# A change to a kernel

A Trainium2 kernel in Tile. Each change is traced through the code before it is run; then its result is given, and at the end why.

## The inputs

From the reference program:

~~~python
kernel_name = 'mk_adaln_ffn_d1_seqx_r2_fff9f0'
~~~

The reference program's inputs, by name, type and shape:

~~~text
x: float32 [4, 1024, 512]
cond_256: float32 [4, 128]
L0_cond_q_right: float32 [4, 128]
L0_cond_spectral_gate: float32 [1, 1, 1, 128]
L0_ffn_gate_w: float32 [8, 512]
L0_ffn_fc1_w: float32 [8, 2048, 512]
L0_ffn_fc1_b: float32 [8, 1, 2048]
L0_ffn_fc2_w: float32 [8, 2048, 512]
L0_ffn_fc2_b: float32 [8, 1, 512]
~~~

## The kernel

This version passes the check below. Parts that the changes do not touch are left out, as marked.

~~~python
from contextlib import ExitStack
import concourse.bass as bass
import concourse.tile as tile
from concourse import mybir
from concourse.ap import dram_disjoint_views
from concourse.masks import make_identity, make_upper_triangular
from concourse._compat import with_exitstack
F32 = mybir.dt.float32
BF16 = mybir.dt.bfloat16
F16 = mybir.dt.float16
I32 = mybir.dt.int32
AF = mybir.ActivationFunctionType
ALU = mybir.AluOpType
AX = mybir.AxisListType
PSUM = bass.MemoryType.PSUM
P = 128
D = 512
NJ = 4
E = 8
K = 2
H = 2048
N = 4096
NT = N // P
CAP = K * (N // E)
NS = E * CAP // P
HALF = 512
PER = HALF // P
NG = 4
HG = H // NG
HB = HG // 2
NHC = H // P
DB = D // 2
EPS = 1e-8
CW = 32
QT = P // CW
SIGN_L = ((1, -1, -1, -1), (1, 1, -1, 1), (1, 1, 1, -1), (1, -1, 1, 1))
SIGN_R = ((1, 1, 1, 1), (-1, 1, -1, 1), (-1, 1, 1, -1), (-1, -1, 1, 1))
# ... lines 38 to 50 left out
):
    nc = tc.nc
    V = nc.vector
    const = ctx.enter_context(tc.tile_pool(name="const", bufs=1))
    wpool = ctx.enter_context(tc.tile_pool(name="wpool", bufs=2))
    wsum = ctx.enter_context(tc.tile_pool(name="wsum", bufs=1))
    dram = ctx.enter_context(tc.tile_pool(name="dram", bufs=1, space=bass.MemoryType.DRAM))
    choice = dram.tile([N, 4], F32, name="choice")
    q_sb = const.tile([P, 33 + NJ * E], F32, name="q_sb")
    gw_sb = q_sb[:, 33:].rearrange("p (i e) -> p i e", e=E)
    b1_sb = const.tile([P, E, NHC], F32, name="b1_sb")
    nc.sync.dma_start(q_sb, small)
    nc.scalar.dma_start(b1_sb, b1)
    ident = const.tile([P, P], F32, name="ident")
    picked = const.tile([P, NT, 4], F32, name="picked")
    M = const.tile([P, NJ, NJ], F32, name="M")
    slot_tok = const.tile([P, NS], I32, name="slot_tok")
    slot_add = const.tile([P, NS], I32, name="slot_add")
    slot_cho = const.tile([P, NS], I32, name="slot_cho")
    def load_w1(k):
        e, g = divmod(k, NG)
        w = wpool.tile([P, 2, 2, 2, HB], F32, tag="w1", name=f"w1_{k}")
        nc.sync.dma_start(w, w1[e, g])
        return w
    def load_w2(k):
        e, g = divmod(k, NG)
        w = wpool.tile([P, 2, 2, D], F32, tag="w2", name=f"w2_{k}")
        nc.sync.dma_start(
            w, w2[e, g * HG : (g + 1) * HG, :].rearrange("(a c p) d -> p a c d", p=P, c=2)
        )
        return w
    def sums(pool, tag, k, shape, b11, b12, b21, b22, minus=False):
        t = [pool.tile(shape, F32, tag=f"{tag}{i}", name=f"{tag}{i}_{k}") for i in range(4)]
        G = nc.gpsimd
        steps = [
            lambda: G.tensor_tensor(t[0], b12, b11, ALU.subtract),
            lambda: G.tensor_tensor(t[1], b22, t[0], ALU.subtract),
            lambda: G.tensor_tensor(t[2], *((b12, b22) if minus else (b22, b12)), ALU.subtract),
            lambda: G.tensor_tensor(t[3], b21, t[1], ALU.subtract),
        ]
        return [b11, b21, b22, t[3], t[0], t[1], t[2]], steps
    def left1(k, w):
        s = [wsum.tile([P, 2, HB], F32, tag=f"s{i}", name=f"s{i}_{k}") for i in range(4)]
        G = nc.gpsimd
        steps = [
            lambda: G.tensor_tensor(s[0], w[:, 1, 0], w[:, 1, 1], ALU.add),
            lambda: G.tensor_tensor(s[1], s[0], w[:, 0, 0], ALU.subtract),
            lambda: G.tensor_tensor(s[2], w[:, 0, 0], w[:, 1, 0], ALU.subtract),
            lambda: G.tensor_tensor(s[3], w[:, 0, 1], s[1], ALU.subtract),
        ]
        return [w[:, 0, 0], w[:, 0, 1], s[3], w[:, 1, 1], s[0], s[1], s[2]], steps
    HS = HALF // 2
    def left_sub(k, n, block, tag=None):
        G = nc.gpsimd
        t = wsum.tile([P, 4, P], F32, tag=f"sub{tag or n}", name=f"sub{n}_{k}")
        def b(m, c):
            return block[:, c, m * P : (m + 1) * P]
        steps = [
            lambda: G.tensor_tensor(t[:, 0], b(1, 0), b(1, 1), ALU.add),
            lambda: G.tensor_tensor(t[:, 1], t[:, 0], b(0, 0), ALU.subtract),
            lambda: G.tensor_tensor(t[:, 2], b(0, 0), b(1, 0), ALU.subtract),
            lambda: G.tensor_tensor(t[:, 3], b(0, 1), t[:, 1], ALU.subtract),
        ]
        return [b(0, 0), b(0, 1), t[:, 3], b(1, 1), t[:, 0], t[:, 1], t[:, 2]], steps
    def right_sub(pool, e, n, block):
        t = pool.tile([P, 4, HS], F32, tag=f"xsub{n}", name=f"xsub{n}_{e}")
        def b(c, h):
            return block[:, c, h * HS : (h + 1) * HS]
        steps = [
            lambda: V.tensor_tensor(t[:, 0], b(0, 1), b(0, 0), ALU.subtract),
            lambda: V.tensor_tensor(t[:, 1], b(1, 1), t[:, 0], ALU.subtract),
            lambda: V.tensor_tensor(t[:, 2], b(1, 1), b(0, 1), ALU.subtract),
            lambda: V.tensor_tensor(t[:, 3], b(1, 0), t[:, 1], ALU.subtract),
        ]
        return [b(0, 0), b(1, 0), b(1, 1), t[:, 3], t[:, 0], t[:, 1], t[:, 2]], steps
    def right2(k, w):
        return sums(
            wsum,
            "t",
            k,
            [P, 2, DB],
            w[:, 0, :, :DB],
            w[:, 0, :, DB:],
            w[:, 1, :, :DB],
            w[:, 1, :, DB:],
            minus=True,
        )
    KE = K * E
    TG = 16
    GROUPS = NT // TG
    TC = 8
    BIG = 1.5 * 2.0**23
    PT = CAP // P
    WIDE = 40.0
    with ExitStack() as rctx:
        rctx.enter_context(tc.manual_schedule())
        rp = rctx.enter_context(tc.tile_pool(name="rp", bufs=1))
        xp = rctx.enter_context(tc.tile_pool(name="xp", bufs=GROUPS * NJ))
        gp = rctx.enter_context(tc.tile_pool(name="gp", bufs=2))
        oh = rctx.enter_context(tc.tile_pool(name="oh", bufs=2))
        rps = rctx.enter_context(tc.tile_pool(name="rps", bufs=2, space=PSUM))
        tps = rctx.enter_context(tc.tile_pool(name="tps", bufs=1, space=PSUM))
        def bank(pool, tag, n=""):
            return pool.tile([P, 512], F32, tag=tag, name=f"{tag}{n}")
        xb = {}
        for g in range(GROUPS):
            for j in range(NJ):
                xb[g, j] = xp.tile([P, QT, TG * CW], F32, tag="xb", name=f"xb{g}_{j}")
                nc.sync.dma_start(xb[g, j], xt[g, j])
        w1_next, w2_next = load_w1(0), load_w2(0)
        sign = rp.tile([P, 2, NJ, NJ], F32, name="sign")
# ... lines 162 to 167 left out
        eps = rp.tile([P, 1], F32, name="eps")
        V.memset(eps, EPS)
        PK = 2
        Gw = rp.tile([P, PK, NJ, CW], F32, name="Gw")
        V.memset(Gw, 0.0)
        make_identity(nc, ident)
        upper = rp.tile([P, P], BF16, name="upper")
        make_upper_triangular(nc, upper, 1.0, diag=False)
        ones = rp.tile([P, P], BF16, name="ones")
        nc.gpsimd.memset(ones, 1.0)
        def iota(shape, pattern, base, mult, name):
            i = rp.tile(shape, I32, name=name + "_i")
            nc.gpsimd.iota(i, pattern=pattern, base=base, channel_multiplier=mult)
            return i
        MID = N // 2
        TILES = [P, E, PT]
# ... lines 184 to 195 left out
        SUM = 4
        PAD = TG - SUM
        cnt = [
            [rp.tile([P, PAD + TG + 1, KE], BF16, name=f"cnt{g}_{i}") for i in range(3)]
# ... lines 200 to 205 left out
        ss = rp.tile([P, 2], F32, name="ss")
        sq = rp.tile([P, 2, NJ], F32, name="sq")
        for s in range(2):
            nc.scalar.activation(sq[:, s], q4[:, s, 0, :], AF.Square, accum_out=ss[:, s : s + 1])
        rt = rp.tile([P, 2], F32, name="rt")
        nc.scalar.activation(rt, ss, AF.Sqrt, bias=eps)
        LR = rp.tile([P, 2, NJ, NJ], F32, name="LR")
        V.tensor_tensor(LR, q4, sign, ALU.mult)
        CUBE = [P, NJ, NJ, NJ]
        prod = rp.tile(CUBE, F32, name="prod")
# ... lines 216 to 222 left out
        GC = [P, NJ, E, NJ]
        gprod = rp.tile(GC, F32, name="gprod")
# ... lines 225 to 230 left out
        G = rp.tile([P, NJ, E], F32, name="G")
        V.tensor_reduce(G, gprod, AX.X, ALU.add)
        rr = rp.tile([P, 2], F32, name="rr")
        V.reciprocal(rr, rt)
        rt2 = rp.tile([P, 2], F32, name="rt2")
# ... lines 236 to 238 left out
        norm = rp.tile([P, 1], F32, name="norm")
# ... lines 240 to 243 left out
        rev = rp.tile([P, E], F32, name="rev")
        V.tensor_copy(rev, rev_i)
        mid = (P - 1) / 2
        lane = rp.tile([P, P, TC, K], F16, name="lane")
        tile_no = rp.tile([P, E, PT, TC, K], F16, name="tile_no")
        for k in range(K):
            lane_f = rp.tile([P, P], F32, name=f"lane_f{k}")
# ... lines 251 to 258 left out
            tile_f = rp.tile(TILES, F32, name=f"tile_f{k}")
# ... lines 260 to 266 left out
        tok_f = rp.tile([P, NT], F32, name="tok_f")
        V.tensor_copy(tok_f, tok_i)
        tok_no = rp.tile([P, NT, K], F16, name="tok_no")
        V.tensor_copy(tok_no, tok_f.unsqueeze(2).to_broadcast([P, NT, K]))
        place = rp.tile([P, PT], F32, name="place")
# ... lines 272 to 275 left out
        second = rp.tile([P, NT], F32, name="second")
        rank_first = rp.tile([P, NT, K], F32, name="rank_first")
        tok_ps = bank(tps, "tok_ps")[:, : K * NS].rearrange("p (k s) -> p k s", k=K)
        BK = TG // PK
# ... lines 280 to 293 left out
        def turned(g):
            t = gp.tile([P, BK, CW], F32, tag="lt", name=f"lts{g}")
            V.transpose(t.rearrange("p t w -> p (t w)"), lt_ps[g])
            lg[g] = t[:, :, : PK * E].rearrange("p b (s e) -> p s b e", s=PK)
        def choose(g):
            ts = slice(g * TG, (g + 1) * TG)
            mask = cnt[g][0][:, PAD : PAD + TG].rearrange("p t (k e) -> p t k e", k=K)
            def over_e(a):
                return a.unsqueeze(2).to_broadcast(T8)
            mx = gp.tile([P, TG], F32, tag="mx", name=f"mx{g}")
            V.tensor_reduce(mx.rearrange("p (s b) -> p s b", s=PK), lg[g], AX.X, ALU.max)
            d = gp.tile(T8, F32, tag="d", name=f"d{g}")
# ... lines 306 to 313 left out
            ex = gp.tile(T8, F32, tag="ex", name=f"ex{g}")
            nc.scalar.activation(ex, d, AF.Exp)
            q = gp.tile(T8, F32, tag="q", name=f"q{g}")
            V.scalar_tensor_tensor(q, d, 0.0, revb, ALU.is_equal, ALU.mult)
            for k in range(K):
# ... lines 319 to 321 left out
                if k == 0:
                    V.scalar_tensor_tensor(ex, mask[:, :, 0, :], -2.0, ex, ALU.mult, ALU.add)
                    V.tensor_reduce(second[:, ts], ex, AX.X, ALU.max)
                    q = gp.tile(T8, F32, tag="q", name=f"q1{g}")
# ... lines 326 to 352 left out
        def places(g):
            each = [P, TG, K]
            r = gp.tile([P, TG, KE], F32, tag="r", name=f"r{g}")
# ... lines 356 to 358 left out
            loc = gp.tile(each, F32, tag="loc", name=f"loc{g}")
            V.tensor_reduce(loc, r.rearrange("p t (k e) -> p t k e", k=K), AX.X, ALU.add)
            h = gp.tile(each, F32, tag="h", name=f"h{g}")
            V.tensor_scalar(h, loc, 1.0 / P, BIG, ALU.mult, ALU.add)
            V.tensor_scalar(h, h, BIG, None, ALU.subtract)
            lo = gp.tile(each, F16, tag="lo", name=f"lo{g}")
            hi = gp.tile(each, F16, tag="hi", name=f"hi{g}")
# ... lines 366 to 370 left out
        A, W = {}, {}
        def one_hots(g, c, hi, lo, parts=1, by_tile=True):
# ... lines 373 to 377 left out
            B = oh.tile(of_tile, F16, tag="B", name=f"B{g}_{c}")
            W[g, c] = oh.tile(of_tile, F16, tag="W", name=f"W{g}_{c}")
            A[g, c] = oh.tile([P, P, TC * K], F16, tag="A", name=f"A{g}_{c}")
# ... lines 381 to 399 left out
        def tokens(g, c):
            for t in range(TC):
                for k in range(K):
                    nc.tensor.matmul(
                        tok_ps[:, k, :],
                        lhsT=A[g, c][:, :, t * K + k],
                        rhs=W[g, c][:, :, t * K + k],
                        start=g == 0 and c == 0 and t == 0 and k == 0,
                        stop=g == GROUPS - 1 and c == TG // TC - 1 and t == TC - 1,
                        skip_group_check=True,
                    )
        last = GROUPS - 1
# ... lines 412 to 426 left out
        total = rp.tile([P, KE], F32, name="total")
# ... lines 428 to 431 left out
        SE = [P, E, PT]
        placed = place.unsqueeze(1).to_broadcast(SE)
        left = [rp.tile(SE, F32, name=f"left{k}") for k in range(K)]
        has = rp.tile([P, K, E, PT], F32, name="has")
        any_ = rp.tile(SE, F32, name="any")
        has0 = has[:, 0]
        def of_e(k):
            return total[:, k * E : (k + 1) * E].unsqueeze(2).to_broadcast(SE)
        Q = nc.gpsimd
        Q.tensor_tensor(left[0], of_e(0), placed, ALU.subtract)
        Q.tensor_scalar(has0, left[0], 0.5, None, ALU.is_ge)
        Q.tensor_scalar(has[:, 1], has0, -1.0, 1.0, ALU.mult, ALU.add)
# ... lines 444 to 453 left out
        tok = rp.tile([P, K, NS], F32, name="tok")
        V.tensor_tensor(tok, tok_ps, has.rearrange("p k e s -> p k (e s)"), ALU.mult)
        tokf = rp.tile([P, NS], F32, name="tokf")
# ... lines 457 to 459 left out
        den = rp.tile([P, NT], F32, name="den")
# ... lines 461 to 464 left out
        t = rp.tile([P, NS], F32, name="t")
        V.tensor_scalar(t, tokf, -(P - 1) / 2, 1.0 / P, ALU.add, ALU.mult)
        V.tensor_scalar(t, t, BIG, None, ALU.add)
        V.tensor_scalar(t, t, BIG, None, ALU.subtract)
        u = rp.tile([P, NS], F32, name="u")
        V.scalar_tensor_tensor(u, t, -float(P), tokf, ALU.mult, ALU.add)
        V.scalar_tensor_tensor(u, u, float(NT), t, ALU.mult, ALU.add)
        V.tensor_copy(slot_cho, u)
    hp = ctx.enter_context(tc.tile_pool(name="hp", bufs=1))
    xdp = ctx.enter_context(tc.tile_pool(name="xdp", bufs=2))
    xtp = ctx.enter_context(tc.tile_pool(name="xtp", bufs=1))
    xgp = ctx.enter_context(tc.tile_pool(name="xgp", bufs=1))
    op = ctx.enter_context(tc.tile_pool(name="op", bufs=1))
    ap = ctx.enter_context(tc.tile_pool(name="ap", bufs=1))
    sp = ctx.enter_context(tc.tile_pool(name="sp", bufs=2))
    ps_x = ctx.enter_context(tc.tile_pool(name="ps_x", bufs=1, space=PSUM))
    ps_1 = ctx.enter_context(tc.tile_pool(name="ps_1", bufs=4, space=PSUM))
    ps_2 = ctx.enter_context(tc.tile_pool(name="ps_2", bufs=3, space=PSUM))
    SLOTS = CAP // P
    LEFT, RIGHT = slice(0, DB), slice(DB, D)
    STORED = (0, 1, 4, 5, 2, 3, 6, 7)
    NK = E * NG
    LAG = 2
    slots_of = [xgp.tile([P, PER, D], F32, name=f"rows{half}") for half in range(2)]
    def gather(e, st, src, at):
        t = slots_of[at // PER][:, at % PER]
        s = e * SLOTS + st
        nc.gpsimd.indirect_dma_start(
            out=t,
            out_offset=None,
            in_=src,
            in_offset=bass.IndirectOffsetOnAxis(ap=slot_tok[:, s : s + 1], axis=0),
        )
        return t
    def bank1(name):
        return ps_1.tile([P, HALF], F32, tag="p1", name=name)
    beside = [hp.tile([P, 4, 2, HALF], F32, name=f"beside{i}") for i in range(2)]
    unused = [hp.tile([P, 2, HALF], F32, name=f"hidden{i}") for i in range(3)]
    stored, turned_of = {}, {}
    out_of = dram_disjoint_views(out, SLOTS)
    class Rows:
        def __init__(self, e):
            self.e = e
            self.c = sp.tile([P, SLOTS, 4], F32, tag="c", name=f"c_{e}")
            self.w = sp.tile([P, SLOTS], F32, tag="w", name=f"w_{e}")
            self.rows = [None] * SLOTS
        def gather_choice(self, st):
            s = self.e * SLOTS + st
            nc.gpsimd.indirect_dma_start(
                out=self.c[:, st, :],
                out_offset=None,
                in_=choice,
                in_offset=bass.IndirectOffsetOnAxis(ap=slot_cho[:, s : s + 1], axis=0),
            )
        def gather_rows(self, st):
            assert self.e == E - 1 or STORED.index(st) in turned_of[self.e + 1]
            self.rows[st] = gather(self.e, st, out, STORED.index(st))
        def weights(self):
            mine = sp.tile([P, SLOTS, K], F32, tag="mine", name=f"mine_{self.e}")
            V.tensor_scalar(mine, self.c[:, :, K:], float(E - self.e), None, ALU.is_equal)
            V.tensor_tensor(mine, mine, self.c[:, :, :K], ALU.mult)
            V.tensor_reduce(self.w, mine, AX.X, ALU.add)
        def weigh(self, st, acc, columns=slice(0, D)):
            r = self.rows[st][:, columns]
            V.scalar_tensor_tensor(r, acc, self.w[:, st : st + 1], r, ALU.mult, ALU.add)
        def scatter(self, st):
            s = self.e * SLOTS + st
            stored.setdefault(self.e, set()).add(st)
            nc.gpsimd.indirect_dma_start(
                out=out_of[st],
                out_offset=bass.IndirectOffsetOnAxis(ap=slot_add[:, s : s + 1], axis=0),
                in_=self.rows[st],
                in_offset=None,
                bounds_check=N - 1,
                oob_is_err=False,
            )
        def store(self, st, acc):
            if self.e == E - 1:
                self.weigh(st, acc)
                self.scatter(st)
                return
            nc.scalar.activation(acc, acc, AF.Copy, scale=self.w[:, st : st + 1])
            r = self.rows[st]
            nc.gpsimd.tensor_tensor(r, acc, r, ALU.add)
            self.scatter(st)
    class Slots:
        def __init__(self, e):
            self.e = e
            self.a = xdp.tile([P, NJ, HALF], F32, tag="xa", name=f"xa_{e}")
            self.c = xtp.tile([P, 2, HALF], F32, tag="xc", name=f"xc_{e}")
            self.b = xdp.tile([P, 2, HALF], F32, tag="xb", name=f"xb_{e}")
            self.rotated = 0
        def gather(self, half):
            for st in range(half * PER, (half + 1) * PER):
                gather(self.e, st, x, st)
        def gather_ahead(self, t, half, st):
            s = self.e * SLOTS + half * PER + st
            nc.gpsimd.indirect_dma_start(
                out=t,
                out_offset=None,
                in_=xq,
                in_offset=bass.IndirectOffsetOnAxis(ap=slot_tok[:, s : s + 1], axis=0),
            )
        def exchange(self, t, half, at, b):
            assert self.e == 1 or all(
                STORED[half * PER + st] in stored[self.e - 2] for st in range(at, at + t.shape[1])
            )
            for q in range(QT):
                nc.sync.dma_start(
                    slots_of[half][
                        q * CW : (q + 1) * CW, at : at + t.shape[1], b * P : (b + 1) * P
                    ],
                    t[b * CW : (b + 1) * CW, :, q * P : (q + 1) * P],
                )
        def arrive(self, half, part):
            n = PER if half == 0 else 2
            t = self.a if half == 0 else self.b
            at = part // 2 * n
            if part % 2 == 0:
                return [
                    lambda st=st: self.gather_ahead(t[:, st], half, at + st) for st in range(n)
                ]
            return [lambda b=b: self.exchange(t, half, at, b) for b in range(QT)]
        def turn_squares(self, half, j, t):
            V.transpose(
                t.rearrange("p (a w) -> p a w", w=CW),
                slots_of[half].rearrange("p s (q j w) -> p j (s q) w", q=QT, j=NJ)[:, j],
            )
            if j == NJ - 1:
                for st in range(PER):
                    turned_of.setdefault(self.e, set()).add(half * PER + st)
        def steps(self, half):
            bank = {}
            def squares(j):
                bank[j] = self.bank(half, j, ps_x, "xps")
                self.turn_squares(half, j, bank[j])
            for j in range(NJ):
                yield lambda j=j: squares(j)
                if j == 0:
                    yield lambda: [self.add(half, i, 0, bank[0]) for i in range(2)]
                    yield lambda: [self.add(half, i, 0, bank[0]) for i in range(2, NJ)]
                    continue
                for i in range(NJ):
                    yield lambda i=i, j=j: self.add(half, i, j, bank[j])
        def of(self, half, i):
            return self.a[:, i] if half == 0 else (self.c[:, i] if i < 2 else self.b[:, i - 2])
        def bank(self, half, j, pool, tag):
            return pool.tile([P, HALF], F32, tag=tag, name=f"xps_{self.e}_{half}_{j}")
        def transpose(self, half, j, st, t):
            nc.tensor.transpose(
                t[:, st * P : (st + 1) * P], slots_of[half][:, st, j * P : (j + 1) * P], ident
            )
        def add(self, half, i, j, t):
            self.rotated += i == NJ - 1
            self.weighted(self.of(half, i), i, j, t)
        def weighted(self, to, i, j, t):
            if j == 0:
                nc.scalar.activation(to, t, AF.Copy, scale=M[:, i, 0:1])
            else:
                V.scalar_tensor_tensor(to, t, M[:, i, j : j + 1], to, ALU.mult, ALU.add)
        def factors(self):
            return sums(
                xtp,
                "x",
                self.e,
                [P, 2, HALF],
                self.a[:, :2],
                self.c,
                self.a[:, 2:],
                self.b,
            )
    now = [0, 0]
    background = []
    fetches = []
    def turn(n=1):
        for _ in range(n):
            if background:
                background.pop(0)()
        if fetches:
            fetches.pop(0)()
    def product2(out, st0, factors, n, first, tiles=range(2)):
        for m in tiles:
            for c in range(2):
                nc.tensor.matmul(
                    out[m] if isinstance(out, list) else out[:, m],
                    lhsT=factors[0][n][:, c, (st0 + m) * P : (st0 + m + 1) * P],
                    rhs=factors[1][n][:, c, :],
                    start=first and c == 0 and (m == 0 or isinstance(out, list)),
                    stop=c == 1,
                    skip_group_check=True,
                )
        if st0 + 2 == PER and 1 in tiles and n in (2, 4, 5):
            unused.append(factors[0][n])
            if n == 2 and waiting:
                background.insert(0, waiting.pop())
    waiting = []
    def chain(k):
        h11, h22, h21, r12 = (beside[k % 2][:, i] for i in range(4))
        s1, s2 = unused.pop(0), unused.pop(0)
        hidden[k] = [h11, h21, None, h22, s1, s2, r12]
        def last():
            hidden[k][2] = s4 = unused.pop(0)
            V.tensor_tensor(s4, h21, s2, ALU.subtract)
        background[:0] = [
            lambda: V.scalar_tensor_tensor(s1, r12, 0.0, h22, ALU.max, ALU.add),
            lambda: V.tensor_tensor(s2, s1, h11, ALU.subtract),
            lambda: V.scalar_tensor_tensor(r12, r12, 0.0, h11, ALU.max, ALU.subtract),
        ]
        (waiting if k else background).append(last)
    hidden = {}
    def relu(h):
        nc.scalar.activation(h, h, AF.Relu)
    def within(out, subs, n, i, first=False):
        nc.tensor.matmul(
            out,
            lhsT=subs[0][n][i],
            rhs=subs[1][n][i],
            start=first,
            stop=True,
            skip_group_check=True,
        )
    def layer1(k, factors, subs):
        e, g = divmod(k, NG)
        lo, hi = (b1_sb[:, e, g * 4 + 2 * a : g * 4 + 2 * a + 2] for a in range(2))
        h = beside[k % 2]
        h11, h22, h21, r12 = (h[:, i] for i in range(4))
        A, B = slice(0, HS), slice(HS, HALF)
        a = [bank1(f"a{m}_{k}") for m in range(2)]
        def half(out, m, n, first):
            for c in range(2):
                nc.tensor.matmul(
                    out,
                    lhsT=factors[0][n][:, c, m * P : (m + 1) * P],
                    rhs=factors[1][n][:, c, :],
                    start=first and c == 0,
                    stop=c == 1,
                    skip_group_check=True,
                )
        for m in range(2):
            half(a[m], m, 0, True)
            nc.scalar.activation(h11[:, m], a[m], AF.Identity, bias=lo[:, m : m + 1])
            if m == 1:
                nc.scalar.activation(r12[:, m], a[m], AF.Identity, bias=lo[:, m : m + 1])
                nc.scalar.activation(h21[:, m], a[m], AF.Identity, bias=hi[:, m : m + 1])
            yield
        def singles(bank, n, first=False):
            within(bank[:, A], subs, n, 1, first)
            within(bank[:, B], subs, n, 2)
        def both(bank, n, o, i, first=False):
            within(bank[:, A], subs, n, i, first)
            within(bank[:, B], subs, o, i)
        def add(two, m, half, bank):
            to = two[:, :, m, half]
            V.tensor_tensor(to, bank.rearrange("p (n s) -> p n s", n=2), to, ALU.add)
        def add_twice(two, bank):
            to = two[:, :, :, B]
            term = bank.rearrange("p (n s) -> p n s", n=2).unsqueeze(2).to_broadcast([P, 2, 2, HS])
            V.tensor_tensor(to, term, to, ALU.add)
        def add_to_both(two, m, half, term):
            to = two[:, :, m, half]
            V.tensor_tensor(to, term.unsqueeze(1).to_broadcast([P, 2, HS]), to, ALU.add)
        def add_twice_to_both(two, term):
            to = two[:, :, :, B]
            term = term.unsqueeze(1).unsqueeze(1).to_broadcast([P, 2, 2, HS])
            V.tensor_tensor(to, term, to, ALU.add)
        def add_pair(one, bank):
            V.tensor_tensor(one[:, 0], bank, one[:, 0], ALU.add)
        two, three = h[:, 0:3:2], h[:, 2:4]
        t5 = bank1(f"t5_{k}")
        singles(a[0], 5)
        nc.scalar.activation(r12[:, 0], a[0], AF.Identity, bias=lo[:, 0:1])
        within(t5[:, A], subs, 5, 0, True)
        yield
        singles(a[0], 6)
        nc.scalar.activation(h21[:, 0], a[0], AF.Identity, bias=hi[:, 0:1])
        within(t5[:, B], subs, 5, 4)
        add_to_both(three, 0, A, t5[:, A])
        yield
        t, u = bank1(f"t1_{k}"), bank1(f"u1_{k}")
        within(t5[:, A], subs, 5, 5)
        add_to_both(three, 0, B, t5[:, A])
        add_twice_to_both(three, t5[:, B])
        both(t, 1, 6, 0, True)
        add(two, 0, A, t)
        yield
        within(t5[:, A], subs, 5, 6)
        add_to_both(three, 1, B, t5[:, A])
        both(t, 1, 6, 5)
        add(two, 0, B, t)
        both(u, 1, 6, 4, True)
        add_twice(two, u)
        yield
        within(t5[:, A], subs, 5, 3)
        add_to_both(three, 1, A, t5[:, A])
        both(t, 1, 6, 6)
        add(two, 1, B, t)
        singles(u, 1, True)
        add_pair(h11, u)
        yield
        both(t, 1, 6, 3)
        add(two, 1, A, t)
        relu(h11)
        yield
        nc.scalar.activation(h22[:, 1], h21[:, 1], AF.Copy)
        two = h[:, 1:4:2]
        b, t4 = bank1(f"b_{k}"), bank1(f"t4_{k}")
        singles(b, 4, True)
        V.tensor_tensor(h22[:, 0], b, h21[:, 0], ALU.add)
        within(t4[:, A], subs, 4, 0, True)
        add_to_both(two, 0, A, t4[:, A])
        yield
        within(t4[:, A], subs, 4, 5)
        within(t4[:, B], subs, 4, 4)
        add_to_both(two, 0, B, t4[:, A])
        add_twice_to_both(two, t4[:, B])
        yield
        t, u = bank1(f"t3_{k}"), bank1(f"u3_{k}")
        singles(b, 2)
        within(t4[:, A], subs, 4, 6)
        add_to_both(two, 1, B, t4[:, A])
        both(t, 3, 2, 0, True)
        add_pair(r12, b)
        add(three, 0, A, t)
        yield
        within(t4[:, A], subs, 4, 3)
        add_to_both(two, 1, A, t4[:, A])
        relu(h22)
        both(t, 3, 2, 5)
        add(three, 0, B, t)
        both(u, 3, 2, 4, True)
        add_twice(three, u)
        yield
        both(t, 3, 2, 6)
        add(three, 1, B, t)
        singles(u, 3, True)
        add_pair(h21, u)
        yield
        both(t, 3, 2, 3)
        add(three, 1, A, t)
        relu(h21)
        chain(k)
        yield
    PAIRS = (slice(0, 2 * P), slice(2 * P, 4 * P))
    def layer1_plain(k, w, x):
        e, g = divmod(k, NG)
        lo, hi = (b1_sb[:, e, g * 4 + 2 * a : g * 4 + 2 * a + 2] for a in range(2))
        h11, h22, h21, r12 = (beside[k % 2][:, i] for i in range(4))
        for half in range(2):
            to = ((h11, lo, AF.Relu), (h21, hi, AF.Relu)) if half == 0 else (
                (h22, hi, AF.Relu), (r12, lo, AF.Identity))
            blocks = (0, 1) if half == 0 else (1, 0)
            ps = [[bank1(f"p{half}{n}{m}_{k}") for m in range(2)] for n in range(2)]
            read = None
            parts = PAIRS if half == 0 else (slice(0, HALF),)
            for at, i in ((at, i) for at in parts for i in range(NJ)):
                done = i == NJ - 1 and at.stop == HALF
                for n, block in enumerate(blocks):
                    for m in range(2):
                        nc.tensor.matmul(
                            ps[n][m][:, at],
                            lhsT=w[:, block, i // 2, i % 2, m * P : (m + 1) * P],
                            rhs=x.of(half, i)[:, at],
                            start=i == 0 and at.start == 0,
                            stop=i == NJ - 1,
                            skip_group_check=True,
                        )
                        if read:
                            read()
                            read = None
                        if done:
                            h, bias, func = to[n]
                            read = lambda h=h[:, m], ps=ps[n][m], func=func, b=bias[:, m : m + 1]: (
                                nc.scalar.activation(h, ps, func, bias=b)
                            )
                if done:
                    read()
                if half == 1 and done:
                    chain(k)
                if len(parts) == 1 or i % 2:
                    yield
    def first_layers():
        xs = Slots(0)
# ... lines 847 to 849 left out
        def banks(half):
            return [xs.bank(half, j, *((ps_x, "xps") if j == 3 else (ps_2, "p2"))) for j in range(NJ)]
        def rotated(half):
            t = banks(half)
            for st in range(PER):
                for j in range(NJ):
                    xs.transpose(half, j, st, t[j])
            for i in range(NJ):
                for j in range(NJ):
                    xs.add(half, i, j, t[j])
# ... lines 860 to 877 left out
        xf, fill = xs.factors()
        left_f, w1_t = None, None
        w1_of = {}
        lefts, right_subs = {}, {}
        TURN_OF_SUM = {8: 2, 11: 0, 12: 1, 13: 3}
        nxt = None
        ARRIVE = (
            {
# ... lines 886 to 901 left out
        for k in range(NK):
            e, g = divmod(k, NG)
            if k + 1 < NK:
                w1_t = load_w1(k + 1)
                if k == 0:
                    loaded[1] = load_w2(1)
                w1_of[k + 1] = w1_t
                left_n, steps = left1(k + 1, w1_t)
            else:
                left_n, steps = None, []
            if g == 0 and e + 1 < E:
                nxt = Slots(e + 1)
            fill_n = []
            if g == NG - 1 and e + 1 < E:
                xf_n, fill_n = nxt.factors()
            if k == 0:
                rights[0], more = right2(0, w2_next)
                lefts[1], first_sub = left_sub(1, 1, w1_t[:, 0, 1])
                lefts[6], second_sub = left_sub(1, 6, left_n[6])
                for f in [*more, *steps, *first_sub, *second_sub]:
                    f()
            ahead = {i: [] for i in range(14)}
            def later(steps, turns):
                for f, i in zip(steps, turns):
                    ahead[i].append(f)
            if k:
                lefts[5], more = left_sub(k, 5, left_f[5], 4)
                later(more, (0, 0, 1, 1))
                for n, block, turns in (
                    (2, left_f[2], (2, 3, 4, 4)),
                    (3, w1_of[k][:, 1, 1], (4, 5, 5, 6)),
                ):
                    lefts[n], more = left_sub(k, n, block)
                    later(more, turns)
                if k == 1 or g == 0:
                    for n, turns in (
                        (5, (1, 2, 3, 4)),
                        (6, (2, 3, 4, 5)),
                        (4, (5, 6, 7, 9)),
                        (2, (6, 7, 10, 11)),
                        (3, (7, 10, 11, 12)),
                    ):
                        right_subs[n], more = right_sub(xtp, e, n, xf[n])
                        later(more, turns)
                if k == 1:
                    right_subs[1], more = right_sub(xtp, e, 1, xf[1])
                    later(more, (0, 0, 1, 1))
                its = dict(lefts)
                units = layer1(k, (left_f, xf), (its, right_subs))
            else:
                units = layer1_plain(k, w1_next, xs)
            for i, _ in enumerate(units):
                now[:] = k, i
                if k > 1 and i == 3:
                    loaded[k] = load_w2(k)
                if k:
                    if i == 8 and k + 1 < NK:
                        for n, block, turns in (
                            (1, w1_of[k + 1][:, 0, 1], (8, 8, 9, 9)),
                            (6, left_n[6], (9, 10, 10, 11)),
                        ):
                            lefts[n], more = left_sub(k + 1, n, block)
                            later(more, turns)
                        if g == NG - 1:
                            right_subs[1], more = right_sub(xtp, e + 1, 1, xf_n[1])
                            later(more, (10, 12, 12, 13))
                    if i == 6:
                        its[4], more = left_sub(k, 4, left_f[4])
                        later(more, (6, 6, 7, 7))
                    for f in ahead[i]:
                        f()
                if k == 0 and i == 2:
                    rotated(1)
                    for f in fill:
                        f()
                if k == 0 and i == 1:
                    nc.scalar.dma_start(choice.rearrange("(p t) c -> p t c", p=P), picked)
                    nc.scalar.dma_start(*(a.rearrange("(b r) d -> r b d", r=PT) for a in (out, x)))
                if e + 1 < E:
                    for part in ARRIVE[e > 0].get((g, i), ()):
                        fetches.extend(nxt.arrive(*part))
                    if (g, i) in (((1, 7), (2, 6)) if e else ((1, 11), (2, 6))):
                        background.extend(nxt.steps(g - 1))
                if k and left_n and i in TURN_OF_SUM:
                    steps[TURN_OF_SUM[i]]()
                if k and fill_n and i >= 10:
                    assert nxt.rotated == 2 * NJ
                    fill_n.pop(0)()
                yield
            left_f = left_n
            if g == NG - 1 and e + 1 < E:
                xf = xf_n
    loaded = {}
    rights = {}
    biases = {}
    def load_b2(e):
        b2_sb = op.tile([P, D], F32, tag="b2", name=f"b2_{e}")
        nc.gpsimd.dma_start(b2_sb, b2[e : e + 1, :].to_broadcast([P, D]))
        biases[e] = b2_sb.unsqueeze(1).to_broadcast([P, 4, D])
    def second_layers():
        accs, rows = {}, {}
        def banks(name, separate):
            if separate:
                return [bank1(f"{name}_{m}")[:, :DB] for m in range(2)]
            return ps_2.tile([P, 2, DB], F32, tag="p2", name=name)
        def add(to, a, b):
            if isinstance(a, list):
                for m in range(2):
                    V.tensor_tensor(to[:, m], a[m], b[:, m], ALU.add)
            else:
                V.tensor_tensor(to, a, b, ALU.add)
        def start(k, st0):
            e, g = divmod(k, NG)
            if g == 0:
                before = biases[e]
                accs[st0] = ap.tile([P, 4, D], F32, tag=f"acc{st0}", name=f"acc{st0}_{e}")
            else:
                before = accs[st0]
            a = banks(f"a2_{k}_{st0}", (k, st0) == units[-1])
            v1 = accs[st0][:, :2, :DB]
            product2(a, st0, (hidden[k], rights[k]), 0, True)
            add(v1, a, before[:, :2, :DB])
            return a, v1
        units = [(k, st0) for k in range(NK) for st0 in range(0, PER, 2)]
        a, v1 = start(0, 0)
        yield
        for n, (k, st0) in enumerate(units):
            e, g = divmod(k, NG)
            acc = accs[st0]
            before = biases[e] if g == 0 else acc
            factors = (hidden[k], rights[k])
            if g == 2 and st0 == 0:
                r = rows[e] = Rows(e)
                fetches.extend(lambda st=st, r=r: r.gather_choice(st) for st in range(SLOTS))
            if g == (NG - 1 if e + 1 < E else 2) and st0 == 0:
                fetches.extend(lambda st=st, r=rows[e]: r.gather_rows(st) for st in STORED)
            if g == NG - 1 and st0 == 0:
                background.append(rows[e].weights)
                if e + 1 < E:
                    fetches.append(lambda e=e: load_b2(e + 1))
# ... lines 1042 to 1045 left out
            b = ps_2.tile([P, 2, DB], F32, tag="p2", name=f"b2_{k}_{st0}")
            product2(b, st0, factors, 1, True)
            V.tensor_tensor(o11, b, v1, ALU.add)
            yield
            product2(a, st0, factors, 5, False)
            add(o12, a, i12)
            yield
            tiles = STORED[2 * st0 : 2 * st0 + 4]
            last = n + 1 == len(units)
            if last:
                while background or fetches:
                    turn()
                r = rows[e]
                for m in range(2):
                    r.weigh(tiles[m], o11[:, m], LEFT)
                    r.weigh(tiles[m], o12[:, m], RIGHT)
                    r.weigh(tiles[2 + m], i21[:, m], LEFT)
                b = banks("b_last", True)
                product2(b, st0, factors, 4, True)
                add(o22, b, i22)
                product2(a, st0, factors, 6, False)
# ... lines 1067 to 1077 left out
                return
            product2(b, st0, factors, 4, True)
            yield
            product2(a, st0, factors, 6, False)
            V.tensor_tensor(o22, a, i22, ALU.add)
            V.tensor_tensor(o22, b, o22, ALU.add)
            yield
            last_of_group = st0 + 2 == PER
            if last_of_group and k + 1 < NK:
                rights[k + 1], more = right2(k + 1, loaded[k + 1])
            ahead = start(*units[n + 1])
            yield
            product2(a, st0, factors, 3, False)
            V.tensor_tensor(o21, a, i21, ALU.add)
            if last_of_group and k + 1 < NK:
                for f in more[:3]:
                    f()
            yield
            product2(b, st0, factors, 2, False)
            V.tensor_tensor(o12, b, o12, ALU.add)
            if last_of_group and k + 1 < NK:
                more[3]()
            if g == NG - 1:
                for i, st in enumerate(tiles):
                    background.append(
                        lambda st=st, r=rows[e], a=acc[:, i, :]: r.store(st, a)
                    )
            yield
            a, v1 = ahead
    PACE = (
        [(1, 1)] * 2 + [(1, 1)] * 4 + [(0, 0)] + [(0, 1)] * 5 + [(1, 1), (0, 0)],
        [(1, 1)] * 4 + [(1, 2), (0, 2), (0, 0), (0, 1), (0, 1), (0, 0), (1, 1), (0, 0), (1, 1), (0, 0)],
        [(1, 1)] * 2 + [(2, 1)] * 2 + [(1, 2), (1, 1), (0, 0), (0, 1), (0, 1), (0, 0), (1, 1), (0, 0), (1, 1), (0, 0)],
        [(1, 1)] * 6 + [(0, 0)] + [(0, 1)] * 4 + [(1, 2), (1, 2), (1, 1)],
    )
    with tc.manual_schedule():
        first, second = first_layers(), second_layers()
        for _ in range(2 * NJ + LAG):
            next(first)
            turn()
        going = True
        while going:
            going = False
            for n, gen in enumerate((first, second)):
                if next(gen, "end") != "end":
                    going = True
                k, i = now
                turn(1 if k in (0, NK - 1) else PACE[3 if k == 1 else min(k % NG, 2)][i][n])
        while background:
            turn()
def kernel(**inputs):
    import numpy as np
    import concourse.bacc as bacc
    from concourse.bass_utils import run_bass_kernel_spmd
    a = {k: np.asarray(v) for k, v in inputs.items()}
    x = np.ascontiguousarray(a["x"]).reshape(N, D)
    cross = [i ^ k for i in range(NJ) for k in range(NJ)]
    small = np.concatenate(
        [
            a["cond_256"].T[:, cross],
            a["L0_cond_q_right"].T[:, cross],
            a["L0_cond_spectral_gate"].reshape(1, P).T,
            a["L0_ffn_gate_w"].reshape(E, NJ, P).transpose(2, 1, 0).reshape(P, NJ * E),
        ],
        axis=1,
    )
    laid = {
        "x": x,
        "xq": x.reshape(N, NJ, 4, 32).transpose(0, 2, 1, 3).reshape(N, D),
        "xt": x.reshape(2, 16, 4, 32, NJ, P).transpose(0, 4, 5, 2, 1, 3),
        "small": small,
        "b1": a["L0_ffn_fc1_b"].reshape(E, NHC, P).transpose(2, 0, 1),
        "w1": a["L0_ffn_fc1_w"].reshape(E, NG, 2, HB, 2, 2, P).transpose(0, 1, 6, 2, 4, 5, 3),
        "w2": a["L0_ffn_fc2_w"],
        "b2": a["L0_ffn_fc2_b"].reshape(E, D),
    }
    nc = bacc.Bacc("TRN2", target_bir_lowering=False, num_devices=1)
    arrays, args = {}, []
    for name, v in laid.items():
        v = np.ascontiguousarray(v)
        arrays[f"in_{name}_dram"] = v
        args.append(
            nc.dram_tensor(
                f"in_{name}_dram", v.shape, mybir.dt.from_np(v.dtype), kind="ExternalInput"
            ).ap()
        )
    args.append(nc.dram_tensor("out_0_dram", (N, D), F32, kind="ExternalOutput").ap())
    with tile.TileContext(nc) as tc:
        kernel_body(tc, *args)
    r = run_bass_kernel_spmd(nc, [arrays], core_ids=[0])
    return r.results[0]["out_0_dram"].reshape(4, 1024, D)
~~~

## The check

Each version is built for the chip and then run in the instruction-level simulator with its race detector on. The run must end, and the outputs must be finite and agree with the reference within bounds. A version can fail by a data race, a semaphore race, a deadlock, NaN or inf, wrong values, a read of memory that it has not written, or a refusal by the build. The simulator fills memory that was never written with NaN and refuses most reads of bytes that still belong to an earlier tile. Tile gives a tile its slot at its first write; tiles of one tag take their slots in the order in which the code first writes them, while other ready work may be reordered; a deadlock over slots is found when the kernel is built.

## Change 1, to the kernel above

~~~diff
--- before.py
+++ after.py
@@ -499,6 +499,9 @@
     def bank1(name):
         return ps_1.tile([P, HALF], F32, tag="p1", name=name)
     beside = [hp.tile([P, 4, 2, HALF], F32, name=f"beside{i}") for i in range(2)]
+    b1_over = const.tile([P, E, NG, 2], F32, name="b1_over")
+    by_half = b1_sb.rearrange("p e (g a m) -> p e g a m", a=2, m=2)
+    nc.gpsimd.tensor_tensor(b1_over, by_half[:, :, :, 1], by_half[:, :, :, 0], ALU.subtract)
     unused = [hp.tile([P, 2, HALF], F32, name=f"hidden{i}") for i in range(3)]
     stored, turned_of = {}, {}
     out_of = dram_disjoint_views(out, SLOTS)
@@ -686,6 +689,7 @@
     def layer1(k, factors, subs):
         e, g = divmod(k, NG)
         lo, hi = (b1_sb[:, e, g * 4 + 2 * a : g * 4 + 2 * a + 2] for a in range(2))
+        over = b1_over[:, e, g]
         h = beside[k % 2]
         h11, h22, h21, r12 = (h[:, i] for i in range(4))
         A, B = slice(0, HS), slice(HS, HALF)
@@ -705,7 +709,6 @@
             nc.scalar.activation(h11[:, m], a[m], AF.Identity, bias=lo[:, m : m + 1])
             if m == 1:
                 nc.scalar.activation(r12[:, m], a[m], AF.Identity, bias=lo[:, m : m + 1])
-                nc.scalar.activation(h21[:, m], a[m], AF.Identity, bias=hi[:, m : m + 1])
             yield
         def singles(bank, n, first=False):
             within(bank[:, A], subs, n, 1, first)
@@ -720,6 +723,8 @@
             to = two[:, :, :, B]
             term = bank.rearrange("p (n s) -> p n s", n=2).unsqueeze(2).to_broadcast([P, 2, 2, HS])
             V.tensor_tensor(to, term, to, ALU.add)
+        def add_once(to, term):
+            V.tensor_tensor(to, term, to, ALU.add)
         def add_to_both(two, m, half, term):
             to = two[:, :, m, half]
             V.tensor_tensor(to, term.unsqueeze(1).to_broadcast([P, 2, HS]), to, ALU.add)
@@ -729,71 +734,72 @@
             V.tensor_tensor(to, term, to, ALU.add)
         def add_pair(one, bank):
             V.tensor_tensor(one[:, 0], bank, one[:, 0], ALU.add)
-        two, three = h[:, 0:3:2], h[:, 2:4]
+        two, three, four = h[:, 0:3:2], h[:, 2:4], h[:, 1:4:2]
         t5 = bank1(f"t5_{k}")
         singles(a[0], 5)
         nc.scalar.activation(r12[:, 0], a[0], AF.Identity, bias=lo[:, 0:1])
         within(t5[:, A], subs, 5, 0, True)
         yield
-        singles(a[0], 6)
-        nc.scalar.activation(h21[:, 0], a[0], AF.Identity, bias=hi[:, 0:1])
         within(t5[:, B], subs, 5, 4)
-        add_to_both(three, 0, A, t5[:, A])
-        yield
-        t, u = bank1(f"t1_{k}"), bank1(f"u1_{k}")
+        add_once(r12[:, 0, A], t5[:, A])
+        yield
         within(t5[:, A], subs, 5, 5)
-        add_to_both(three, 0, B, t5[:, A])
-        add_twice_to_both(three, t5[:, B])
+        add_once(r12[:, 0, B], t5[:, A])
+        add_once(r12[:, :, B], t5[:, B].unsqueeze(1).to_broadcast([P, 2, HS]))
+        yield
+        u = bank1(f"u1_{k}")
+        within(t5[:, A], subs, 5, 6)
+        add_once(r12[:, 1, B], t5[:, A])
+        singles(u, 6, True)
+        V.scalar_tensor_tensor(h21[:, 0], u, over[:, 0:1], r12[:, 0], ALU.add, ALU.add)
+        yield
+        t = bank1(f"t1_{k}")
+        within(t5[:, A], subs, 5, 3)
+        add_once(r12[:, 1, A], t5[:, A])
+        nc.scalar.activation(h21[:, 1], r12[:, 1], AF.Identity, bias=over[:, 1:2])
         both(t, 1, 6, 0, True)
         add(two, 0, A, t)
         yield
-        within(t5[:, A], subs, 5, 6)
-        add_to_both(three, 1, B, t5[:, A])
         both(t, 1, 6, 5)
         add(two, 0, B, t)
         both(u, 1, 6, 4, True)
         add_twice(two, u)
         yield
-        within(t5[:, A], subs, 5, 3)
-        add_to_both(three, 1, A, t5[:, A])
+        b, t4 = bank1(f"b_{k}"), bank1(f"t4_{k}")
         both(t, 1, 6, 6)
         add(two, 1, B, t)
         singles(u, 1, True)
         add_pair(h11, u)
+        singles(b, 4, True)
+        V.tensor_tensor(h22[:, 0], b, h21[:, 0], ALU.add)
+        within(t4[:, A], subs, 4, 0, True)
+        add_to_both(four, 0, A, t4[:, A])
         yield
         both(t, 1, 6, 3)
         add(two, 1, A, t)
         relu(h11)
-        yield
         nc.scalar.activation(h22[:, 1], h21[:, 1], AF.Copy)
-        two = h[:, 1:4:2]
-        b, t4 = bank1(f"b_{k}"), bank1(f"t4_{k}")
-        singles(b, 4, True)
-        V.tensor_tensor(h22[:, 0], b, h21[:, 0], ALU.add)
-        within(t4[:, A], subs, 4, 0, True)
-        add_to_both(two, 0, A, t4[:, A])
-        yield
         within(t4[:, A], subs, 4, 5)
         within(t4[:, B], subs, 4, 4)
-        add_to_both(two, 0, B, t4[:, A])
-        add_twice_to_both(two, t4[:, B])
+        add_to_both(four, 0, B, t4[:, A])
         yield
         t, u = bank1(f"t3_{k}"), bank1(f"u3_{k}")
         singles(b, 2)
-        within(t4[:, A], subs, 4, 6)
-        add_to_both(two, 1, B, t4[:, A])
+        add_twice_to_both(four, t4[:, B])
         both(t, 3, 2, 0, True)
         add_pair(r12, b)
         add(three, 0, A, t)
         yield
-        within(t4[:, A], subs, 4, 3)
-        add_to_both(two, 1, A, t4[:, A])
-        relu(h22)
+        within(t4[:, A], subs, 4, 6)
+        add_to_both(four, 1, B, t4[:, A])
         both(t, 3, 2, 5)
         add(three, 0, B, t)
         both(u, 3, 2, 4, True)
         add_twice(three, u)
         yield
+        within(t4[:, A], subs, 4, 3)
+        add_to_both(four, 1, A, t4[:, A])
+        relu(h22)
         both(t, 3, 2, 6)
         add(three, 1, B, t)
         singles(u, 3, True)
@@ -928,24 +934,24 @@
                 lefts[5], more = left_sub(k, 5, left_f[5], 4)
                 later(more, (0, 0, 1, 1))
                 for n, block, turns in (
-                    (2, left_f[2], (2, 3, 4, 4)),
-                    (3, w1_of[k][:, 1, 1], (4, 5, 5, 6)),
+                    (2, left_f[2], (2, 2, 3, 4)),
+                    (3, w1_of[k][:, 1, 1], (6, 7, 7, 8)),
                 ):
                     lefts[n], more = left_sub(k, n, block)
                     later(more, turns)
                 if k == 1 or g == 0:
                     for n, turns in (
                         (5, (1, 2, 3, 4)),
-                        (6, (2, 3, 4, 5)),
-                        (4, (5, 6, 7, 9)),
-                        (2, (6, 7, 10, 11)),
-                        (3, (7, 10, 11, 12)),
+                        (6, (4, 5, 5, 7)),
+                        (4, (7, 7, 9, 9)),
+                        (2, (7, 8, 9, 11)),
+                        (3, (8, 9, 11, 12)),
                     ):
                         right_subs[n], more = right_sub(xtp, e, n, xf[n])
                         later(more, turns)
                 if k == 1:
                     right_subs[1], more = right_sub(xtp, e, 1, xf[1])
-                    later(more, (0, 0, 1, 1))
+                    later(more, (2, 3, 4, 5))
                 its = dict(lefts)
                 units = layer1(k, (left_f, xf), (its, right_subs))
             else:
@@ -962,12 +968,12 @@
                         ):
                             lefts[n], more = left_sub(k + 1, n, block)
                             later(more, turns)
-                        if g == NG - 1:
-                            right_subs[1], more = right_sub(xtp, e + 1, 1, xf_n[1])
-                            later(more, (10, 12, 12, 13))
-                    if i == 6:
+                    if i == 9 and k + 1 < NK and g == NG - 1:
+                        right_subs[1], more = right_sub(xtp, e + 1, 1, xf_n[1])
+                        later(more, (11, 12, 12, 13))
+                    if i == 5:
                         its[4], more = left_sub(k, 4, left_f[4])
-                        later(more, (6, 6, 7, 7))
+                        later(more, (5, 5, 6, 6))
                     for f in ahead[i]:
                         f()
                 if k == 0 and i == 2:
@@ -976,11 +982,12 @@
                         f()
                 if k == 0 and i == 1:
                     nc.scalar.dma_start(choice.rearrange("(p t) c -> p t c", p=P), picked)
+                if k == 1 and i == 13:
                     nc.scalar.dma_start(*(a.rearrange("(b r) d -> r b d", r=PT) for a in (out, x)))
                 if e + 1 < E:
                     for part in ARRIVE[e > 0].get((g, i), ()):
                         fetches.extend(nxt.arrive(*part))
-                    if (g, i) in (((1, 7), (2, 6)) if e else ((1, 11), (2, 6))):
+                    if (g, i) in ((1, 7), (2, 6)):
                         background.extend(nxt.steps(g - 1))
                 if k and left_n and i in TURN_OF_SUM:
                     steps[TURN_OF_SUM[i]]()
@@ -1106,9 +1113,9 @@
             a, v1 = ahead
     PACE = (
         [(1, 1)] * 2 + [(1, 1)] * 4 + [(0, 0)] + [(0, 1)] * 5 + [(1, 1), (0, 0)],
-        [(1, 1)] * 4 + [(1, 2), (0, 2), (0, 0), (0, 1), (0, 1), (0, 0), (1, 1), (0, 0), (1, 1), (0, 0)],
-        [(1, 1)] * 2 + [(2, 1)] * 2 + [(1, 2), (1, 1), (0, 0), (0, 1), (0, 1), (0, 0), (1, 1), (0, 0), (1, 1), (0, 0)],
-        [(1, 1)] * 6 + [(0, 0)] + [(0, 1)] * 4 + [(1, 2), (1, 2), (1, 1)],
+        [(1, 1)] * 4 + [(0, 0), (1, 2), (0, 0), (1, 1), (0, 1), (1, 1), (0, 0), (0, 1), (2, 1), (0, 1)],
+        [(1, 1)] * 2
+        + [(1, 2), (0, 1), (0, 0), (1, 2), (0, 0), (1, 1), (0, 1), (1, 1), (0, 0), (0, 1), (2, 1), (0, 1)],
     )
     with tc.manual_schedule():
         first, second = first_layers(), second_layers()
@@ -1122,7 +1129,7 @@
                 if next(gen, "end") != "end":
                     going = True
                 k, i = now
-                turn(1 if k in (0, NK - 1) else PACE[3 if k == 1 else min(k % NG, 2)][i][n])
+                turn(1 if k in (0, NK - 1) else PACE[min(k % NG, 2)][i][n])
         while background:
             turn()
 def kernel(**inputs):
~~~

### Trace

1. The diff, hunk by hunk.
   - A const tile `b1_over` [P,8,4,2] is written by GpSimd from `b1_sb`.
   - `layer1` gains `over` and loses the ScalarE start of `h21[:, 1]`.
   - `add_once` is new. The products into `h11`, `h22`, `h21`, `r12` (h indices 0 to 3) move between yields, and so do the p1 banks `u`, `t`, `b`, `t4`.
   - The turns of left subs 2, 3, 4, right subs 6, 4, 2, 3, 1, and next-expert right sub 1 change (tags `sub*`, `xsub*`).
   - The `out` copy from `x` moves from k=0,i=1 to k=1,i=13.
   - `nxt.steps` for e=0 moves from (1,11) to (1,7).
   - `PACE` loses its fourth row.
   - `TURN_OF_SUM`, `left1` and the `bufs` of all pools are untouched.

2. `b1_over`. NHC=16 splits as g=4, a=2, m=2. `by_half[:, :, :, 1]` is a=1 (`hi`) and index 0 is `lo`, so both operands are [P,8,4,2]. The bytes come from `nc.scalar.dma_start(b1_sb, b1)`. All operands are F32 in SBUF, which GpSimd may access. The tile adds 64 elements, 256 bytes per partition.

3. Does the new `h21` have the right value?
   - `r12[:,0]` is product 0 + singles 5 + `lo`, plus t5 in A (segment 3) and in B (segment 4, twice). `h21[:,0]` at segment 5 is `u` (singles 6) + (hi-lo) + `r12[:,0]`.
   - `r12[:,1]` gets its B terms at segments 4 and 5 and its A term at 6. Then the Identity activation adds `over`.
   - These equal the old sums, since both outputs formerly received the same t5 terms.
   - `scalar_tensor_tensor` has one PSUM tensor input, `u`, which the Trainium skill's PSUM page allows on VectorE.

4. Is `h22` formed at a good point? `h22[:,0]` at segment 8 follows the `two` adds of segments 6 and 7. `h22[:,1]` is copied at segment 9, after `add(two, 1, A, t)`. The double add `add_twice_to_both(four, t4[:, B])` comes at segment 10, after the copy. The sums hold.

5. PSUM tag p1, four slots. The order is a0, a1, t5, u1, t1, b, t4, t3, u3. t1 can take the slot of a1 (last read segment 1); b that of a0 (segment 2); t4 that of t5 (segment 6); t3 that of u1 (segment 8); u3 that of t1 (segment 9). Each predecessor has ended in the code before its successor's first write. `u` restarts with `first=True` after it is read. `t5[:, B]` has no start, but the start of (5,0) cleared the bank's bits, so it overwrites.

6. Segment numbers. The new generator yields 14 times, 0 to 13, as before, and `ahead[i]` runs after segment i. A sub block therefore needs its turn at or before segment-1.
   - Right 5: turns 1,2,3,4 for segments 3,4,5,6.
   - Right 6: step 0 at 4 and step 1 at 5 for segment 7; step 2 at 5 for 8; step 3 at 7 for 9.
   - Right 1 at k=1: 2,3,4,5 for segments 7 to 9.
   - Right 4: 7,7,9,9 for segments 9,9,11,12.
   - Right 2: 7,8,9,11, and right 3: 8,9,11,12, for segments 11 to 13.
   - Left 4: 5,5,6,6 for segment 8 on. Left 2 is complete at 4 for segment 10. Left 3 is complete at 8 for 11 and 12.

   Every operand is written first.

7. Shared tag `sub4`: left 5 and left 4. Left 5's computed parts are last used at segment 5 by (5,6). (5,3) uses raw `b(1,1)`. Left 4 is first written at turn 5, after segment 5. `sub1` is rewritten at turn 8 after `singles(u, 1, True)` in segment 8. `sub6` is rewritten at 9, after segment 8's (6,6). These close.

8. Raw blocks need the same question: when are the `left1` sums replaced? `left1` returns index 6 = `s[2]`, index 4 = `s[0]`, in `wsum`, bufs=1. `TURN_OF_SUM = {8: 2, 11: 0, 12: 1, 13: 3}`, so body 8 of k issues `G.tensor_tensor(s[2], ...)` for k+1. In the old order `both(t, 1, 6, 3)` was segment 7, before body 8. Now it is segment 9. Its B half calls `within(bank[:, B], subs, 6, 3)`, whose lhsT is `b(1, 1)` of block `left_f[6]`, which is `s2_k` itself. So for k=1, s2_2 is first written at (1,8) while s2_1 still has a reader at (1,9). One slot holds both.

9. Does the second sum do likewise? Old (4,3) was segment 11, and body 11 then rewrote `s[0]`. New `within(t4[:, A], subs, 4, 3)` is segment 12, reading `b(1,1)` of `left_f[4]` = `s0_k`. Body 11 writes s0_{k+1}. This is the same crossing. `s[1]` (last raw use segment 6, rewritten at 12) and `s[3]` (last use segment 10 for index 2, rewritten at 13) are fine.

10. What becomes of s2_2's first write? A tile's release depends on all its accessors, so the slot is not free until the segment 9 matmul has been placed. The loop runs inside `with tc.manual_schedule():`, so the GpSimd write stands ahead of that matmul in the given order. If the whole order is kept, the write waits for a release that lies behind it: a cycle. If only the order per engine counted, PE could run on: segment 9 needs right 6 (turn 7), VectorE's read of `t`, and second-layer factors that are already written, none behind the stalled GpSimd instruction. The printed lines do not settle that latitude. The old turns sit exactly one place after each last reader, which fits a strict order.

11. Remaining places.
   - The copy into `out` at (1,13) precedes `gather_rows`, which starts with second-layer k=3 for e=0.
   - Next-expert x sums: index 4 is last read raw at segment 8 and rewritten at 10; index 3 is last read raw at 12 and rewritten at 13.
   - `xsub1` is last read at 9 and written at 11.
   - Whether e=0's rows arrive before `nxt.steps` at (1,7) rests on `ARRIVE`, whose lines are left out.
   - `PACE` rows 1 and 2 each have 14 entries.

12. Weighing. Arithmetic, PSUM slots and sub blocks hold. The fault met first is the single-slot `s2`: its successor is written at (1,8), before its last reader at (1,9). `s0` repeats it at 11 against 12. Slot tracking prevents a silent overwrite, so the likely result is a slot deadlock found at build. The remaining doubt is whether manual scheduling lets PE pass the blocked write, and the unseen arrival table.

Verdict before the run: it deadlocks (chance of passing: 12 in 100).

### Result

The version passed the check. It also gave the right result on a Trainium2 chip.

## Why change 1 passed

A near version read memory that it had not written, or went out of bounds:

~~~text
RuntimeError: Attempt to read data for sbuf tensor xsub1_1_1518 (id: 196) accessed memory that's potentially conflicting with
  - xsub1_0_810 (line 116, id: 152)
~~~

From that version to this one:

~~~diff
--- before.py
+++ after.py
@@ -969,7 +969,7 @@
                             lefts[n], more = left_sub(k + 1, n, block)
                             later(more, turns)
-                        if g == NG - 1:
-                            right_subs[1], more = right_sub(xtp, e + 1, 1, xf_n[1])
-                            later(more, (11, 12, 12, 13))
+                    if i == 9 and k + 1 < NK and g == NG - 1:
+                        right_subs[1], more = right_sub(xtp, e + 1, 1, xf_n[1])
+                        later(more, (11, 12, 12, 13))
                     if i == 5:
                         its[4], more = left_sub(k, 4, left_f[4])
@@ -993,5 +993,5 @@
                     steps[TURN_OF_SUM[i]]()
                 if k and fill_n and i >= 10:
-                    print(k,i,nxt.rotated,len(background)); assert nxt.rotated == 2 * NJ
+                    assert nxt.rotated == 2 * NJ
                     fill_n.pop(0)()
                 yield
~~~

The fragile place is the name `right_subs[1]`. `layer1(k, (left_f, xf), (its, right_subs))` receives a copy of the left dictionary (`its = dict(lefts)`) but the right dictionary itself. `within` looks up `rhs=subs[1][n][i]` only when its segment runs. The change moves `both(t, 1, 6, 3)`, the last reader of right sub 1, from segment 7 to segment 9. That reader takes index 3, the computed part `t[:, 3]`.

The near version still rebound `right_subs[1]` in the `i == 8` body. Segment 9 then read the next expert's tile, whose first step is at turn 11. The message fits: a read for `xsub1_1` met bytes of `xsub1_0`. It does not name the matmul, but this one is the likely reader. The line `if i == 9 and k + 1 < NK and g == NG - 1:` runs after segment 9 and keeps the old tile under the name. The old kernel was safe at 8 because its reader stood in segment 7. The rule comes from the code and the message.

The crossings of `s2` (written at 8, read at 9) and `s0` (11, 12) exist in this version and did no harm. The GpSimd write waits for PE's read, and segment 9's own operands are issued before that write. That order across engines is inferred from the pass.

The trace in hindsight. Step 12 went wrong. It called "a slot deadlock found at build" the likely result, although step 10 had traced segment 9 and found "none behind the stalled GpSimd instruction". The check's text says other ready work may be reordered, which favours the reading per engine.

Step 10 propped up the strict reading with "The old turns sit exactly one place after each last reader". A recount refutes it: `s2` had 7 and 8, `s0` had 11 and 11, and `s[1]` had 6 and 12.

Step 9 gives `s[3]` a last use at segment 10. `both(t, 3, 2, 3)` reads its `b(1, 1)` in segment 13. The write at turn 13 comes after it, so the close stands.

Step 11 checked when the `xsub1` bytes are written, but no step asked when the name is rebound. `its = dict(lefts)` beside the uncopied `right_subs` showed that risk.

To carry over. When readers move between yields of a generator that holds a live dictionary, compare the turn of each rebinding with the segment of the last lookup, apart from the turn of the tile's first write. For a crossing on a tag with one slot, trace whether the late reader depends on anything queued behind the waiting write before forecasting a deadlock.
